# Layer stack with GRU, Mamba, LSTM, attention and mixture-of-experts stages

A Trainium2 kernel in raw Bass, and a series of changes to it. Each change is traced through the code, then its result is given.

The kernel keeps `X` and `G`, 32 blocks of 128 steps, in SBUF and works on them stage by stage. Each `Stage` call queues one instruction on an engine and returns a token, and later calls take such tokens as waits; these tokens are what orders the engines. `run` steps generator lanes in turn, so a `yield` in a lane decides how the lanes' instructions interleave in the queues. In the Mamba stage a convolution lane on PSUM banks 6 and 7 fills three rotating buffers, handed over through `cvready` and `cvfree`. Two workers, on banks 0 to 2 and 3 to 5, take alternate units of four blocks, and `decay` prepares each block one ahead.

## The inputs

The reference program's inputs, by name, type and shape:

~~~text
x: float32 [32, 128, 128]
cond_1024: float32 [32, 128]
L0_cond_W_z: float32 [128, 128]
L0_cond_U_z: float32 [128, 128]
L0_cond_C_z: float32 [128, 128]
L0_cond_b_z: float32 [128]
L0_cond_W_r: float32 [128, 128]
L0_cond_U_r: float32 [128, 128]
L0_cond_C_r: float32 [128, 128]
L0_cond_b_r: float32 [128]
L0_cond_W: float32 [128, 128]
L0_cond_U: float32 [128, 128]
L0_cond_C: float32 [128, 128]
L0_cond_b: float32 [128]
L0_attn_W_in: float32 [128, 648]
L0_attn_conv_w: float32 [384, 16]
L0_attn_conv_b: float32 [384]
L0_attn_dt_bias: float32 [8]
L0_attn_A_log: float32 [8]
L0_attn_D: float32 [8]
L0_attn_init_states: float32 [8, 32, 64]
L0_attn_norm_w: float32 [256]
L0_attn_W_out: float32 [256, 128]
L0_attn_W_nl: float32 [128, 128]
L0_attn_b_nl: float32 [128]
L0_cond2_WQ_w: float32 [128, 1024]
L0_cond2_WQ_b: float32 [1024]
L0_cond2_WK_w: float32 [128, 1024]
L0_cond2_WK_b: float32 [1024]
L0_cond2_WV_w: float32 [128, 1024]
L0_cond2_WV_b: float32 [1024]
L0_cond2_WO_w: float32 [1024, 128]
L0_cond2_WO_b: float32 [128]
L0_ffn_router_kernel_DE: float32 [128, 8]
L0_ffn_kernel_gating_EDF: float32 [8, 128, 256]
L0_ffn_kernel_up_EDF: float32 [8, 128, 256]
L0_ffn_kernel_down_EFD: float32 [8, 256, 128]
L1_cond_Wx: float32 [128, 512]
L1_cond_Wh: float32 [128, 512]
L1_cond_b: float32 [512]
L1_attn_wq: float32 [128, 128]
L1_attn_bq: float32 [128]
L1_attn_wk: float32 [128, 128]
L1_attn_bk: float32 [128]
L1_attn_wv: float32 [128, 128]
L1_attn_bv: float32 [128]
L1_attn_wo: float32 [128, 128]
L1_attn_bo: float32 [128]
L1_attn_rel_bias: float32 [32, 16]
L1_cond2_Wx: float32 [128, 512]
L1_cond2_Wh: float32 [128, 512]
L1_cond2_b: float32 [512]
L1_ffn_sw1: float32 [128, 256]
L1_ffn_sw2: float32 [128, 256]
L1_ffn_sw3: float32 [256, 128]
L1_ffn_ew1: float32 [8, 128, 256]
L1_ffn_ew2: float32 [8, 128, 256]
L1_ffn_ew3: float32 [8, 256, 128]
L1_ffn_rw: float32 [128, 8]
L1_ffn_rb: float32 [8]
~~~

## The kernel

This version passes the check below. Parts that the changes do not touch are left out, as marked.

~~~python
import concourse.bass as bass
from concourse import mybir
from contextlib import ExitStack
F32 = mybir.dt.float32
BF16 = mybir.dt.bfloat16
ALU = mybir.AluOpType
ACT = mybir.ActivationFunctionType
AX = mybir.AxisListType
class Tok:
    def __init__(self, sem, step):
        self.sem, self.step, self.used, self.value = sem, step, False, None
class Counter:
    def __init__(self, prog, name):
        self.h = prog.ctx.enter_context(prog.nc.semaphore(name))
        self.count = 0
class Prog:
    ENG = ("tensor", "scalar", "vector", "gpsimd", "sync")
    def __init__(self, nc, ctx):
        self.nc, self.ctx = nc, ctx
        self.q = {e: [] for e in self.ENG}
    def sb(self, name, shape, dt=F32):
        return self.ctx.enter_context(self.nc.sbuf_tensor(name, shape, dt))
    def bank(self, name):
        return self.ctx.enter_context(self.nc.psum_tensor(name, [128, 512], F32))
    def counter(self, name):
        return Counter(self, name)
# ... lines 27 to 29 left out
        def take(w):
            if isinstance(w, (list, tuple)):
                for x in w:
                    take(x)
            elif w is not None:
                w.used = True
                flat.append(w)
# ... lines 37 to 66 left out
class Stage:
    def __init__(self, p, name):
        self.p, self.name, self.c, self.latest = p, name, {}, {}
    def put(self, eng, fn, waits):
        if eng not in self.c:
            self.c[eng] = self.p.counter(f"s_{self.name}_{eng}")
        t = self.latest[eng] = self.p.put(eng, self.c[eng], fn, waits)
        return t
    def end(self):
        return list(self.latest.values())
    def mm(self, out, lhsT, rhs, start, stop, *waits):
        return self.put("tensor", lambda e: e.matmul(out, lhsT, rhs, start=start, stop=stop, skip_group_check=True), waits)
    def tr(self, out, in_, ident, *waits):
        return self.put("tensor", lambda e: e.transpose(out, in_, ident), waits)
    def act(self, out, in_, func, *waits, bias=0.0, scale=1.0):
        return self.put("scalar", lambda e: e.activation(out, in_, func, bias=bias, scale=scale), waits)
    def actsum(self, out, in_, func, total, *waits):
        return self.put("scalar", lambda e: e.activation(out, in_, func, accum_out=total), waits)
    def tt(self, out, a, b, op, *waits, eng="vector"):
        return self.put(eng, lambda e: e.tensor_tensor(out, a, b, op), waits)
    def ts(self, out, a, s1, s2, op0, op1, *waits, eng="vector"):
        if op1 is None:
            return self.put(eng, lambda e: e.tensor_scalar(out, a, s1, None, op0), waits)
        return self.put(eng, lambda e: e.tensor_scalar(out, a, s1, s2, op0, op1), waits)
    def stt(self, out, a, s, b, op0, op1, *waits):
        return self.put("vector", lambda e: e.scalar_tensor_tensor(out=out, in0=a, scalar=s, in1=b, op0=op0, op1=op1), waits)
    def cp(self, out, a, *waits, eng="vector"):
        return self.put(eng, lambda e: e.tensor_copy(out, a), waits)
    def red(self, out, a, op, *waits):
        return self.put("vector", lambda e: e.tensor_reduce(out, a, axis=AX.X, op=op), waits)
    def recip(self, out, a, *waits):
        return self.put("vector", lambda e: e.reciprocal(out, a), waits)
    def memset(self, out, v, *waits, eng="gpsimd"):
        return self.put(eng, lambda e: e.memset(out, v), waits)
    def sel(self, out, in_, op, fill, base, pattern, cm, *waits):
        return self.put("gpsimd", lambda e: e.affine_select(out=out, in_=in_, compare_op=op, fill=fill, base=base,
                                                            pattern=pattern, channel_multiplier=cm), waits)
def run(*lanes):
    lanes = [list(x) if isinstance(x, tuple) else [x, 1] for x in lanes]
    while lanes:
        for l in list(lanes):
            for _ in range(l[1]):
                try:
                    next(l[0])
                except StopIteration:
                    lanes.remove(l)
                    break
NB, T, D = 32, 128, 128
N = NB * T
def bc(ap, axis, n):
    a = ap.unsqueeze(axis)
    shape = list(a.shape)
    shape[axis] = n
    return a.broadcast_to(shape)
def program(nc, I, out, only=None, dbg=None):
    ctx = ExitStack()
    with ctx:
        p = Prog(nc, ctx)
        K = Kernel(p, I, out)
        K.consts()
        if only is None:
            K.all()
        else:
            K.one(only, dbg)
        p.emit()
class Kernel:
    def __init__(self, p, I, out):
        self.p, self.I, self.out = p, I, out
        sb = p.sb
        self.X = sb("X", [128, NB, T])
        self.G = sb("G", [128, NB, T])
        self.bank = [p.bank(f"B{i}") for i in range(8)]
        self.tX = None
        self.tG = None
        self.ndma = 0
        self.open = []
        self.moefree = None
        self.cattfree = None
        self.final = False
        self.cout = p.counter('s_out')
        self.tGfree = None
        self.work = sb("work", [128, 78 * 256])
        self.moew = sb("moew", [128, 27 * 256])
        self.catt = sb("catt", [128, 36 * 256])
        self.wfree = []
        self.NT = 5
        self.CY = 4
        self.WY = 2
        self.lag1, self.lag2 = 12, 1
    def area(self, base, shape, dt=F32):
        n = 1
        for s in shape[1:]:
            n *= s
        words = n if dt == F32 else (n + 1) // 2
        t, at = base
        assert at + words <= t.shape[1], (at, words, t.shape)
        base[1] = at + words
        v = t[0:shape[0], at:at + words]
        if dt != F32:
            v = v.bitcast(dt)
        if len(shape) == 3:
            v = v.rearrange("p (a b) -> p a b", b=shape[2])
        elif len(shape) == 4:
            v = v.rearrange("p (a b c) -> p a b c", b=shape[2], c=shape[3])
        return v
    def load(self, dst, src, *waits, eng="sync", counter=None):
        if counter is None:
            self.ndma += 1
            counter = self.p.counter(f"s_ld{self.ndma}")
        return self.p.put(eng, counter, lambda e: e.dma_start(dst, src), waits, 16)
    def loads(self, pairs, *waits, eng="sync"):
        self.ndma += 1
        c = self.p.counter(f"s_ld{self.ndma}")
        for d, s in pairs:
            t = self.load(d, s, *waits, eng=eng, counter=c)
        return t
    def consts(self):
        p, I = self.p, self.I
        S = self.S0 = Stage(p, "const")
        sb = p.sb
        self.ident = sb("ident", [128, 128])
        self.identb = sb("identb", [128, 128], BF16)
        t = S.memset(self.ident[:], 0.0)
        self.tI = S.sel(self.ident[:], self.ident[:], ALU.not_equal, 1.0, 0, [[-1, 128]], 1, t)
        self.tIb = S.cp(self.identb[:], self.ident[:], self.tI, eng="gpsimd")
        self.tri = sb("tri", [128, 128])
        self.triq = sb("triq", [128, 128])
        self.low = sb("low", [128, 128])
        self.ones = sb("ones", [128, 128])
        t1 = S.memset(self.ones[:], 1.0)
        t = S.sel(self.tri[:], self.ones[:], ALU.is_ge, 0.0, 0, [[1, 128]], -1, t1)
        t2 = S.sel(self.low[:], self.ones[:], ALU.is_gt, 0.0, 0, [[-1, 128]], 1, t1)
        t3 = S.ts(self.triq[:], self.tri[:], 0.25, None, ALU.mult, None, t, eng="gpsimd")
        self.tTri = t3
        self.cond = sb("condt", [32, 128])
        self.condT = sb("condT", [128, 32])
        self.condT2 = sb("condT2", [128, 32])
        tl = self.load(self.cond[:], I["cond_1024"])
        B = self.bank[0]
        t = S.tr(B[:, 0:32], self.cond[:], self.ident[0:32, 0:32], tl, self.tI)
        self.tcond = S.act(self.condT[:], B[:, 0:32], ACT.Copy, t)
        self.tcond2 = S.act(self.condT2[:], B[:, 0:32], ACT.Copy, t, scale=2.0)
# ... lines 209 to 216 left out
    def load_x(self):
        S, I = self.S0, self.I
# ... lines 219 to 225 left out
        for u in range(8):
            B = self.bank[2 + u % 4]
            for j in range(4):
                t = S.tr(B[:, j * 128:(j + 1) * 128], xt[:, 4 * u + j, :], self.ident[:], tok[u // 2], self.tI, cur.get(u % 4))
            dst = self.X[:, 4 * u:4 * u + 4, :].rearrange("p b t -> p (b t)")
            if u % 2:
# ... lines 232 to 236 left out
    def gru(self, banks=(6, 7), zbanks=(4, 5)):
        p, I = self.p, self.I
        S = Stage(p, "gru")
        gw, gb = self.gw, self.gb
        V = p.sb("gV", [128, 3, 32])
# ... lines 242 to 245 left out
        B = self.bank[banks[0]]
# ... lines 247 to 259 left out
        def pre(q):
            BR, BZ = self.bank[banks[q % 2]], self.bank[zbanks[q % 2]]
            R3 = BR[:, 0:256].rearrange("p (s g b) -> p s g b", s=4, g=2)
            Z3 = BZ[:, 0:128].rearrange("p (s b) -> p s b", s=4)
            xq = self.X[:, :, 4 * q:4 * q + 4].rearrange("p b s -> p s b")
            S.mm(BR[:, 0:256].rearrange("p (s c) -> p s c", s=4), self.ident[:],
                 bc(V[:, 1:3, :].rearrange("p g b -> p (g b)"), 1, 4), True, False, tV, self.tI, free[q % 2])
            S.mm(Z3, self.ident[:], bc(V[:, 0, :], 1, 4), True, False)
            yield
            for out, g in ((R3[:, :, 0, :], 1), (R3[:, :, 1, :], 2), (Z3, 0)):
                S.mm(out, gw[:, g, :], xq, False, False, tw, self.tX)
                if g:
                    yield
# ... lines 273 to 278 left out
        for t in range(T):
# ... lines 280 to 282 left out
            B, BZ = self.bank[banks[q]], self.bank[zbanks[q]]
# ... lines 284 to 303 left out
    def lstm(self, li, banks=(6, 7), obanks=(4, 5)):
        p, I = self.p, self.I
        S = Stage(p, f"lstm{li}")
# ... lines 307 to 338 left out
        def pre(q):
            BF, BO = self.bank[banks[q % 2]], self.bank[obanks[q % 2]]
            F3 = BF[:, 0:384].rearrange("p (s g b) -> p s g b", s=4, g=3)
            O3 = BO[:, 0:128].rearrange("p (s b) -> p s b", s=4)
            xq = self.X[:, :, 4 * q:4 * q + 4].rearrange("p b s -> p s b")
            S.mm(F3[:, :, 0:2, :], b3[0:68, :], ind[0:68, :, 0:2, :], True, False, tb, free[q % 2])
            S.mm(F3[:, :, 2, :], b3[0:68, :], ind[0:68, :, 3, :], False, False)
            S.mm(O3, b3[0:68, :], ind[0:68, :, 2, :], True, False)
            for out, g in ((F3[:, :, 0, :], 0), (F3[:, :, 1, :], 1), (F3[:, :, 2, :], 3), (O3, 2)):
                S.mm(out, lw[:, g, :], xq, False, False, tw, self.tX)
                yield
        yield
# ... lines 351 to 355 left out
        for t in range(T):
# ... lines 357 to 359 left out
            B, BO = self.bank[banks[q]], self.bank[obanks[q]]
# ... lines 361 to 379 left out
    def mmh(self, S, B, o, w, h, *waits):
        for j in range(0, 128, 32):
            t = S.mm(B[j:j + 32, o:o + 32], w[:, j:j + 32], h, False, True, *waits)
        return t
    def half3(self, S):
        if not hasattr(self, "h3"):
            self.h3 = self.p.sb("h3", [4, 1])
            t = self.S0.memset(self.h3[:], 0.5)
            self.thalf = self.S0.sel(self.h3[:], self.h3[:], ALU.not_equal, 1.0, -3, [[0, 1]], 1, t)
        return self.h3[:]
    def mamba_prep(self):
        p, I = self.p, self.I
        sb = p.sb
        S = Stage(p, "mprep")
# ... lines 394 to 402 left out
        self.dcol = sb("dcol", [128, 2])
        self.dg = sb("dg", [128, 2, 128])
        self.h0 = sb("h0", [128, 2, 64])
        self.h0T = sb("h0T", [64, 256])
# ... lines 407 to 425 left out
        for c in range(2):
            t = S.ts(self.dg[:, c, :], self.ident[:], self.dcol[:, c:c + 1], None, ALU.mult, None, t, self.tI)
        self.tap = self.area([self.moew, 0], [128, 3 * self.NT, 128])
        for c in range(3):
            for k in range(self.NT):
                tg = S.ts(self.tap[:, c * self.NT + k, :], self.ident[:], self.cw[:, c, k:k + 1], None, ALU.mult, None,
                          ld, self.tI)
        t = [t, tg]
        B = self.bank[1]
        for c in range(2):
            tm = S.tr(B[0:64, c * 128:c * 128 + 128], self.h0[:, c, :], self.ident[:], ld, self.tI)
        t2 = S.act(self.h0T[:], B[0:64, 0:256], ACT.Copy, tm, scale=0.5)
        t3 = S.act(self.alog[:], self.alog[:], ACT.Exp, ld)
# ... lines 439 to 441 left out
    def mamba_dt(self, bs=range(NB)):
        p = self.p
        S = Stage(p, "mdt")
# ... lines 445 to 452 left out
        B = self.bank[0]
        s = slice(n0, n0 + n)
        P = B[:, 0:8 * n].rearrange("p (b h) -> p b h", h=8)
# ... lines 456 to 475 left out
        P2 = B[:, 256:256 + 8 * n].rearrange("p (b h) -> p b h", h=8)
        tm = S.mm(P2, self.tri[:], a, True, True, t, self.tTri)
        t2 = S.act(self.ec[:, s, :], P2, ACT.Exp, tm)
        self.tdt = [t, t2]
    def mamba(self, bs=range(NB), workers=2):
        self.mamba_dt(bs)
        w = [self.work, 0]
        units = [list(bs)[i:i + 4] for i in range(0, len(bs), 4)]
        self.cvb = [self.area(w, [128, 3, 512]) for _ in range(3)]
        self.c0b = [self.area(w, [128, 512]) for _ in range(3)]
        self.cvready, self.cvfree = {}, {}
        gens = [self.mamba_conv(units, w)]
        gens += [self.mamba_worker(k, units, w) for k in range(workers)]
        self.done = []
        return gens
    def mamba_conv(self, units, w):
        S = Stage(self.p, "mconv")
        self.open.append(S)
        ar = lambda *s, dt=F32: self.area(w, list(s), dt)
        XP = [ar(128, 4, 144) for _ in range(3)]
        th = [ar(128, 512) for _ in range(2)]
        NT = self.NT
        BI, BT = self.bank[6], self.bank[7]
# ... lines 499 to 503 left out
        for u, un in enumerate(units):
            while u >= 3 and u - 3 not in self.cvfree:
                yield
            Gu = self.G[:, un[0]:un[0] + 4, :].rearrange("p b t -> p (b t)")
            cv, C0 = self.cvb[u % 3], self.c0b[u % 3]
            fcv = self.cvfree.get(u - 3, self.wfree)
            tks = []
            for c in range(3):
# ... lines 512 to 515 left out
                for k in range(NT):
                    t = S.mm(BT[:], self.tap[:, c * NT + k, :], X[:, :, 1 + k:129 + k], k == 0, k == NT - 1, tx, fT)
                acc = cv[:, c, :].rearrange("p (b t) -> p b t", b=4)
                fT = t = S.act(cv[:, c, :], BT[:], ACT.Identity, t, fcv, bias=self.cb[:, c:c + 1])
                if pend:
                    pend()
                yield
                th2 = [t, t]
                for k in range(NT, 16):
                    for i in range(2):
                        b2 = slice(2 * i, 2 * i + 2)
                        th2[i] = S.stt(acc[:, b2, :], X[:, b2, 1 + k:129 + k], self.cw[:, c, k:k + 1], acc[:, b2, :],
                                       ALU.mult, ALU.add, th2[i])
                    if (k - NT) % self.CY == self.CY - 1:
                        yield
                t = th2
                fX[n % 3] = t
                def silu(t=t, c=c, th_=th_, n=n, cv=cv, C0=C0, u=u, tks=tks, fcv=fcv):
                    ta = S.act(th_, cv[:, c, :], ACT.Tanh, t, fth[n % 2], scale=0.5)
                    if c < 2:
                        t1 = S.stt(cv[:, c, :], th_, 1.0, cv[:, c, :], ALU.add, ALU.mult, ta)
                    else:
                        t1 = S.stt(C0[0:64, :], th_[64:128, :], 1.0, cv[64:128, c, :], ALU.add, ALU.mult, ta, fcv)
                        t1 = S.stt(cv[0:64, c, :], th_[0:64, :], 1.0, cv[0:64, c, :], ALU.add, ALU.mult, ta)
                    fth[n % 2] = t1
                    tks.append(t1)
                    if c == 2:
                        self.cvready[u] = tks
# ... lines 544 to 548 left out
    def mamba_worker(self, wk, units, w):
        p = self.p
        S = Stage(p, f"mamba{wk}")
        self.open.append(S)
        ar = lambda *s, dt=F32: self.area(w, list(s), dt)
        B0, B1, B2 = self.bank[3 * wk:3 * wk + 3]
        wc = [self.catt, wk * 3072]
        E = [self.area(wc, [128, 8, 128]) for _ in range(2)]
        zt = [self.area(wc, [128, 256]) for _ in range(2)]
        xdt = ar(128, 256)
        cbm = ar(128, 128)
        y4 = ar(128, 4, 256)
        sq = ar(128, 256)
        ss = ar(128, 4)
        yT = ar(128, 2, 512)
        tm1 = ar(128, 512)
        fb = [[self.tdt, self.wfree], [self.tb1, self.wfree], self.wfree]
        tE = tY = None
        tyT = ttm = trs = t_yT = tss = None
        fE, fz = [None, None], [None, None]
        seq = [b for u in range(wk, len(units), 2) for b in units[u]]
        ahead = {}
        def decay(n):
            b, k = seq[n], n % 2
            e, z = E[k], zt[k]
            ef = e.rearrange("p h t -> p (h t)")
            t = S.tt(e, bc(self.tri[:], 1, 8), bc(self.adt[:, b, :], 2, 128), ALU.mult, self.tdt, fE[k], eng="gpsimd")
            yield
            t1 = S.mm(B1[:], self.low[:], ef[:, 0:512], True, True, t, fb[1])
            t2 = S.mm(B2[:], self.low[:], ef[:, 512:1024], True, True, fb[2])
            e1 = S.act(ef[:, 0:512], B1[:], ACT.Exp, t1)
            e2 = S.act(ef[:, 512:1024], B2[:], ACT.Exp, t2)
            fb[1], fb[2] = e1, e2
            yield
            t = S.mm(B1[:, 0:256], self.G[:, b, :], self.win[:, 0:256], True, True, fb[1])
            t = S.act(z, B1[:, 0:256], ACT.Tanh, t, fz[k], scale=0.5)
            fb[1] = tz = S.stt(z, z, 1.0, B1[:, 0:256], ALU.add, ALU.mult, t)
            ahead[n] = [e1, e2, tz]
            yield
        for _ in decay(0):
            yield
        n = -1
        for _ in range(self.lag1 * wk):
            yield
        for u in range(wk, len(units), 2):
            un = units[u]
            while u not in self.cvready:
                yield
            tth = [self.cvready[u], self.wfree]
            cv, C0 = self.cvb[u % 3], self.c0b[u % 3]
            ub = slice(un[0], un[0] + 4)
            Gu = self.G[:, ub, :].rearrange("p b t -> p (b t)")
            for j, b in enumerate(un):
                ts_ = slice(j * 128, j * 128 + 128)
                n += 1
                nxt = decay(n + 1) if n + 1 < len(seq) else iter(())
                e, k = E[n % 2], n % 2
                e1, e2, tz = ahead.pop(n)
                S.mm(B2[:, 256:384], cv[0:64, 2, ts_], C0[0:64, ts_], True, True, tth, fb[2])
                for c in range(2):
                    t = S.tr(B2[:, c * 128:c * 128 + 128], cv[:, c, ts_], self.ident[:], tth, self.tI)
                tcbm = S.tt(cbm[:], B2[:, 256:384], self.triq[:], ALU.mult, t, tE, self.tTri)
                txd = S.tt(xdt[:].rearrange("p (h q) -> p h q", h=8), B2[:, 0:256].rearrange("p (h q) -> p h q", h=8),
                           bc(self.dth[:, b, :], 2, 32), ALU.mult, t, tY)
                fb[2] = [tcbm, txd]
                next(nxt, None)
                tE = S.tt(e, e, bc(cbm[:], 1, 8), ALU.mult, e1, e2, tcbm, eng="gpsimd")
                yield
                next(nxt, None)
                yield
                for c in range(2):
                    S.mm(B0[:, c * 128:c * 128 + 128], cv[:, c, ts_], self.dg[:, c, :], c == 0, False, fb[0])
                S.mm(B0[:, 256:512], C0[0:64, ts_], self.h0T[:], False, False)
                yield
                next(nxt, None)
                for h in range(8):
                    for r in range(0, 128, 32):
                        t = S.mm(B0[r:r + 32, h * 32:h * 32 + 32], e[:, h, r:r + 32], xdt[:, h * 32:h * 32 + 32],
                                 False, True, tE, txd)
                fE[k] = tY = t
                y = y4[:, j, :]
                y3 = y.rearrange("p (h q) -> p h q", h=8)
                t = S.tt(y3, B0[:, 256:512].rearrange("p (h q) -> p h q", h=8), bc(self.ec[:, b, :], 2, 32), ALU.mult,
                         t, self.tdt, t_yT)
                t = S.tt(y, y, B0[:, 0:256], ALU.add, t)
                fb[0] = t
                fz[k] = t_y = S.tt(y, y, zt[k], ALU.mult, t, tz)
                tss = S.actsum(sq[:], y, ACT.Square, ss[:, j:j + 1], t_y, trs, tss)
                yield
            self.cvfree[u] = tY
            t = S.ts(ss[:], ss[:], 1 / 256, 4e-5, ALU.mult, ALU.add, tss)
            t = S.recip(ss[:], ss[:], t)
            t = S.act(ss[:], ss[:], ACT.Sqrt, t)
            for j in range(4):
                trs = S.ts(y4[:, j, :], y4[:, j, :], ss[:, j:j + 1], None, ALU.mult, None, t, t_y)
            yield
            yield
            for h in range(2):
                for j in (2 * h, 2 * h + 1):
                    for c in range(2):
                        t = S.tr(B2[:, (j % 2) * 256 + c * 128:(j % 2) * 256 + c * 128 + 128], y4[:, j, c * 128:c * 128 + 128],
                                 self.ident[:], trs, fb[2])
                t_yT = t
                fb[2] = S.act(yT[:, :, h * 256:h * 256 + 256].rearrange("p c (j t) -> p j c t", j=2),
                              B2[:].rearrange("p (j c t) -> p j c t", j=2, c=2), ACT.Copy, t, tyT)
            t = fb[2]
            yield
            for c in range(2):
                tw_ = S.mm(B0[:], self.wout[:, c, :], yT[:, c, :], c == 0, c == 1, t, fb[0], self.tmw)
            tyT = tw_
            t1 = S.act(tm1[:], B0[:], ACT.Square, tw_, ttm)
            t1 = S.ts(tm1[:], tm1[:], 1.0, None, ALU.add, None, t1)
            yield
            t1 = S.recip(tm1[:], tm1[:], t1)
            t1 = S.act(tm1[:], tm1[:], ACT.Sqrt, t1)
            for _ in range(self.WY):
                yield
            t1 = S.tt(tm1[:], tm1[:], B0[:], ALU.mult, t1)
            fb[0] = t1
            yield
            t2 = S.mm(B1[:], self.wnl[:], tm1[:], True, True, t1, fb[1])
            ttm = t2
            Xu = self.X[:, ub, :].rearrange("p b t -> p (b t)")
            t3 = S.stt(Xu, B1[:], self.bnl[:], Xu, ALU.add, ALU.add, t2, self.tX)
            fb[1] = t3
            t4 = S.tt(Xu, Xu, Gu, ALU.add, t3, eng="gpsimd")
            self.done.append(t4)
            yield
    def cond2_prep(self, banks=(0, 1)):
        p, I = self.p, self.I
        S = Stage(p, "cprep")
        ca = [self.catt, 0]
        ar = lambda *s, dt=F32: self.area(ca, list(s), dt)
        self.WQ, self.WK, self.WO = ar(128, 8, 128), ar(128, 8, 128), ar(128, 8, 128)
        self.ckc = ar(128, 2, 8)
        self.bo = ar(128, 1)
        self.Gak = ar(128, NB, 16)
        self.cak = ar(128, NB, 16)
        self.avo = ar(16, NB, 128)
        w = [self.work, 78 * 256 - 20 * 256]
        WV = self.area(w, [128, 8, 128])
        akb = self.area(w, [128, 8, 2, 32])
        avb = self.area(w, [128, 8, 2, 32])
        wqT = self.area(w, [128, 8, 128])
        bqb = self.area(w, [128, 8, 128])
        avt = self.area([self.work, w[1] - 1024], [64, 8, 128])
        bv = p.sb("cbv", [128, 8])
        self.blk = p.sb("blk", [128, 2])
        self.selc = p.sb("selc", [48, 16, 64], BF16)
        self.wprep = None
        W = lambda n: I[n].rearrange("k (c m) -> k c m", c=8)
        col = lambda n: I[n].rearrange("(c p) -> p c", p=128)
        ld = self.loads([(self.WQ, W("L0_cond2_WQ_w")), (self.WK, W("L0_cond2_WK_w")), (WV, W("L0_cond2_WV_w")),
                         (self.WO, I["L0_cond2_WO_w"].rearrange("(c p) n -> p c n", p=128)),
                         (self.bo, I["L0_cond2_WO_b"].rearrange("(p o) -> p o", o=1))] +
                        [(d[:, c:c + 1], I[n][c * 128:c * 128 + 128].rearrange("(p o) -> p o", o=1))
                         for c in range(8) for d, n in ((self.ckc[:, 0, :], "L0_cond2_WQ_b"),
                                                        (self.ckc[:, 1, :], "L0_cond2_WK_b"), (bv, "L0_cond2_WV_b"))],
                        self.wfree, eng="scalar")
        z = S.memset(akb, 0.0, self.wfree)
        z2 = S.memset(avb, 0.0, self.wfree)
        t = S.sel(self.blk[:], self.ones[:, 0:2], ALU.is_ge, 0.0, 0, [[-64, 2]], 1, self.tI, self.tIb, self.tTri)
        self.tblk = S.sel(self.blk[:], self.blk[:], ALU.is_ge, 0.0, 63, [[64, 2]], -1, t)
        t = S.memset(self.selc[:], 0.0)
        for part in range(3):
            t = S.sel(self.selc[:], self.selc[:], ALU.not_equal, 1.0, -16 * part, [[-1, 16], [0, 64]], 1, t)
        self.tsel = t
        B0, B1 = self.bank[banks[0]], self.bank[banks[1]]
        for c in range(8):
            S.mm(B0[:, c * 32:c * 32 + 32], self.WK[:, c, :], self.condT[:], True, True, ld, self.tcond, self.wfree)
            t = S.mm(B0[:, 256 + c * 32:288 + c * 32], WV[:, c, :], self.condT[:], True, True)
        for c in range(8):
            for i in range(2):
                r = slice(64 * i, 64 * i + 64)
                t1 = S.act(akb[r, c, i, :], B0[r, c * 32:c * 32 + 32], ACT.Identity, t, z, bias=self.ckc[r, 1, c:c + 1])
                t1 = S.act(avb[r, c, i, :], B0[r, 256 + c * 32:288 + c * 32], ACT.Identity, t, z2, bias=bv[r, c:c + 1])
        f0 = t1
        f1 = None
        for g in range(2):
            for i in range(4):
                t = S.tr(B1[:, i * 128:i * 128 + 128], self.WQ[:, 4 * g + i, :], self.ident[:], ld, self.tI, f1, self.wfree)
            f1 = S.act(wqT[:, 4 * g:4 * g + 4, :].rearrange("p c m -> p (c m)"), B1[:], ACT.Copy, t)
        tb = S.cp(bqb, bc(self.ckc[:, 0, :], 2, 128), ld)
        for c in range(8):
            t = S.mm(B0[:, c * 64:c * 64 + 64], wqT[:, c, :], akb[:, c].rearrange("p i b -> p (i b)"), True, True, f0, f1)
        t2 = S.act(self.Gak.rearrange("p b (c i) -> p c i b", c=8), B0[:].rearrange("p (c i b) -> p c i b", c=8, i=2),
                   ACT.Copy, t)
        for c in range(8):
# ... lines 737 to 740 left out
        for g in range(2):
            Bk = (B0, B1)[g]
            for i in range(4):
                c = 4 * g + i
# ... lines 745 to 752 left out
    def cond2(self, bs=range(NB), workers=2):
        w = [self.work, 0]
        units = [list(bs)[i:i + 4] for i in range(0, len(bs), 4)]
        self.done = []
        return [self.cond2_worker(k, units[k::workers], w) for k in range(workers)]
    def cond2_worker(self, wk, units, w):
        S = Stage(self.p, f"cond2{wk}")
# ... lines 760 to 762 left out
        KP = ar(128, 8, 4, 130)
# ... lines 764 to 767 left out
        R = ar(128, 64, 4)
        A = ar(128, 4 * 3, 48, dt=BF16)
        AT = ar(48, 3, 512, dt=BF16)
# ... lines 771 to 782 left out
        for un in units:
# ... lines 784 to 786 left out
            for i, b in enumerate(un):
                for r in range(0, 128, 32):
                    t = S.mm(S3[r:r + 32, i, :, 0], self.X[:, b, r:r + 32], self.Gak[:, b, :], i == 0, False,
                             fs, self.tcw, self.tX)
            for c in range(8):
# ... lines 792 to 804 left out
                for j in range(3):
                    for i in range(4):
                        for r in range(0, 128, 32):
                            ts = S.mm(S3[r:r + 32, i, 2 * c:2 * c + 2, j + 1],
                                      pr[xs[j]][:, i * 128 + r:i * 128 + r + 32], self.blk[:], False, False,
                                      tp[j], self.tblk)
                    fpr[xs[j]] = ts
# ... lines 812 to 832 left out
            for i in range(4):
                t1 = S.tr(Bs[0:16, i * 128:i * 128 + 128], Sv[:, i, 0, :], self.ident[:], t, self.tI)
            ta0 = S.act(a0, Bs[0:16, :], ACT.Copy, t1, ta0)
            fs = ta0
            for j in range(3):
                Bt = (Bq, Bq, Bk)[j][:].bitcast(BF16)
                o = (0, 512, 0)[j]
                for i in range(4):
                    t1 = S.tr(Bt[0:48, o + i * 128:o + i * 128 + 128], Av[:, i, j, :, :].rearrange("p q h -> p (q h)"),
                              self.identb[:], tA, self.tIb, fq if j < 2 else fk)
                if j == 1:
# ... lines 844 to 848 left out
            for i, b in enumerate(un):
                to = S.mm(Bs[:, i * 128:i * 128 + 128], self.avo[:, b, :], a0[:, i * 128:i * 128 + 128], i == 0, False,
                          ta0, fs)
            tex = to
            n = 0
            late = []
            def wo(c, av, t):
                def go():
                    nonlocal to
                    fatt[c % 2] = to = S.mm(Bs[:], self.WO[:, c, :], av, False, c == 7, t)
                return go
            for c in range(8):
                prods, xs = [], []
                for j in range(3):
                    x = (x + 1) % 5
                    xs.append(x)
                    Bb = (Bq, Bk)[n % 2]
                    fb = (fq, fk)[n % 2]
                    t1 = S.mm(Bb[:], self.selc[:, 2 * c:2 * c + 2, :].rearrange("p h d -> p (h d)"), AT[:, j, :], True, True,
                              tAT_r, self.tsel, fb)
                    tAT = t1
                    t2 = S.tt(pr[x].rearrange("p (b t) -> p b t", b=4), Bb[:].rearrange("p (b t) -> p b t", b=4),
# ... lines 871 to 897 left out
    def moe_load(self, li):
        I, w = self.I, [self.moew, 0]
        E = 8 + li
# ... lines 901 to 915 left out
    def moe_route(self, li, bs, bank, w):
        p = self.p
        S = Stage(p, f"route{li}")
# ... lines 919 to 921 left out
        if not hasattr(self, "rev"):
# ... lines 923 to 925 left out
            self.selw = p.sb("selw", [24, 8, 128], BF16)
            t = self.S0.memset(self.selw[:], 0.0, self.tI)
            for part in range(3):
                t = self.S0.sel(self.selw[:], self.selw[:], ALU.not_equal, 1.0, -8 * part, [[-1, 8], [0, 128]], 1, t)
# ... lines 930 to 933 left out
        WT = ar(24, n * 128, dt=BF16)
        B = self.bank[bank]
        P = B[:, 0:8 * n].rearrange("p (b e) -> p b e", e=8)
# ... lines 937 to 977 left out
        for i0 in range(0, n, 8):
            for i in range(8):
                tm = S.tr(Bb[0:24, i * 128:i * 128 + 128], Wp[:, i0 + i, :], self.identb[:], t, self.tIb, f)
            f = S.act(WT[:, i0 * 128:i0 * 128 + 1024], Bb[0:24, :], ACT.Copy, tm)
        self.tWT = [f]
        return WT
    def moe(self, li, bs=range(NB), banks=(0, 1, 2, 3, 4, 5)):
        if li and not self.final:
            self.final = True
        self.moe_load(li)
        self.done = []
        return [self.moe_lane(li, bs, banks)]
    def moe_lane(self, li, bs, banks):
        w = [self.work, 0]
        ar = lambda *s, dt=F32: self.area(w, list(s), dt)
        WT = self.moe_route(li, bs, banks[5], w)
        yield
        S = Stage(self.p, f"moe{li}")
# ... lines 996 to 1002 left out
        BG, BU = banks[0:2], banks[2:4]
        BW, BO = self.bank[banks[4]], self.bank[banks[5]]
# ... lines 1005 to 1012 left out
        E = 8 + li
# ... lines 1014 to 1016 left out
        def down(pv):
# ... lines 1018 to 1022 left out
            if last:
# ... lines 1024 to 1027 left out
                else:
                    fO = t2 = S.tt(ot, Xu, BO[:], ALU.add, t, self.tX, tot)
                    for i in range(4):
                        t3 = S.tr(BO[:, i * 128:i * 128 + 128], ot[:, i * 128:i * 128 + 128], self.ident[:], t2, self.tI)
                    tot = t3
                    fO = S.act(og, BO[:], ACT.Copy, t3, self.done[-1] if self.done else None)
                    self.done.append(self.load(self.out[un[0]:un[0] + 4].rearrange("b t d -> t b d"),
                                               og.rearrange("p (b d) -> p b d", b=4), fO, counter=self.cout))
        for u, un in enumerate(units):
            ub = slice(un[0], un[0] + 4)
            Gu = self.G[:, ub, :].rearrange("p b t -> p (b t)")
            for e in range(E):
# ... lines 1040 to 1045 left out
                for fc in range(2):
                    i = k % 2
                    G_, U_ = self.bank[BG[i]], self.bank[BU[i]]
# ... lines 1049 to 1066 left out
    def attn_prep(self, bank=0, waits=None):
        p, I = self.p, self.I
        S = Stage(p, "aprep")
# ... lines 1070 to 1088 left out
        B = self.bank[bank]
        for i in range(4):
            t = S.tr(B[:, i * 128:i * 128 + 128], raw[:, i, :], self.ident[:], ld, self.tI, waits, self.tcond)
        for i in range(4):
            f = S.act(self.awT[i], B[:, i * 128:i * 128 + 128], ACT.Copy, t)
# ... lines 1094 to 1128 left out
    def attn(self, bs=range(NB), workers=2):
        w = [self.work, 0]
        self.scr = [[self.p.nc.dram_tensor(f"scr{k}{i}", [128, 3, 256], BF16, kind="Internal").ap() for i in range(2)]
                    for k in range(workers)]
        units = [list(bs)[i:i + 2] for i in range(0, len(bs), 2)]
        self.done = []
        return [self.attn_worker(k, units[k::workers], w) for k in range(workers)]
    def attn_worker(self, wk, units, w):
        S = Stage(self.p, f"attn{wk}")
# ... lines 1138 to 1145 left out
        Q = ar(51, 16, 256, dt=BF16)
        Kt = ar(51, 16, 256, dt=BF16)
        V = ar(128, 2 * 16, 96)
# ... lines 1149 to 1152 left out
        P = [ar(128, 4, 128) for _ in range(2)]
# ... lines 1154 to 1163 left out
        def pv(i, g, k, te):
            def go():
                nonlocal tpv, to
                for h in range(4):
                    hh = 4 * g + h
                    t = S.mm(B2[:, hh * 9:hh * 9 + 96], P[k][:, h, :], V[:, 16 * i + hh, :], hh == 0, True,
                             te, tV, tone2, f[2])
                fP[k] = t
                if g == 3:
                    tpv = t
                    O = B2[:, 0:144].rearrange("p (h d) -> p h d", h=16)
                    t = S.recip(rc, O[:, :, 8], tpv, to)
                    t = S.tt(o.rearrange("p (h d) -> p h d", h=16), O[:, :, 0:8], bc(rc, 2, 8), ALU.mult, t, to)
                    to = t1 = S.tr(B2[:, 256:384], o, self.ident[:], t)
                    f[2] = S.act(oT[:, i * 128:i * 128 + 128], B2[:, 256:384], ACT.Copy, t1, toT)
            return go
        B0, B1, B2 = banks
        for _ in range(12 * wk):
            yield
        for un in units:
            ub = slice(un[0], un[0] + 2)
            Gu = self.G[:, ub, :].rearrange("p b t -> p (b t)")
            B0, B1, B2 = banks
            t1 = S.mm(B0[:, 0:256], self.awT[0], Gu, True, True, f[0], self.tG, self.taw)
            t1 = S.mm(B0[:, 256:512], self.awT[1], Gu, True, True)
            t2 = None
            for i, b in enumerate(un):
                t2 = S.mm(B1[:, i * 128:i * 128 + 128], self.G[:, b, :], self.awT[2], True, True, f[1])
            for i in range(2):
                ta = S.act(q32[i], B0[:, 256 * i:256 * i + 256], ACT.Identity, t1, tQ, toT, bias=self.ab[:, i:i + 1],
                           scale=0.5 * (8 ** -0.5 if i == 0 else 1.0))
                pa = parts[i]
# ... lines 1196 to 1276 left out
        def go(gens):
            run(*gens)
            e = [s.end() for s in self.open]
            self.open = []
            return e
# ... lines 1282 to 1323 left out
def host_consts():
    import numpy as np
    oh = np.zeros((32, 512), np.float32)
    for j in range(255):
        oh[bucket(j - 127), j] = 1.0
        oh[bucket(j - 127), 256 + 254 - j] = 1.0
    return {"onehot": oh}
def bucket(n):
    import numpy as np
    if n < 16:
        return max(n, 0)
    v = np.log(np.float32(n) / np.float32(16)).astype(np.float32) / np.float32(np.log(128 / 16)) * np.float32(16)
    return min(16 + int(v), 31)
_INS = ['x', 'cond_1024', 'L0_cond_W_z', 'L0_cond_U_z', 'L0_cond_C_z', 'L0_cond_b_z', 'L0_cond_W_r', 'L0_cond_U_r',
# ... lines 1338 to 1345 left out
def kernel(**inputs):
# ... lines 1347 to 1354 left out
    for name, v in data.items():
        a = _np.ascontiguousarray(v)
        arrays[f"in_{name}"] = a
        args[name] = nc.dram_tensor(f"in_{name}", a.shape, _mybir.dt.from_np(a.dtype), kind="ExternalInput").ap()
    out = nc.dram_tensor("out_0", (NB, T, D), F32, kind="ExternalOutput").ap()
# ... lines 1360 to 1363 left out
~~~

## The check

Each version is built for the chip and then run in the instruction-level simulator with its race detector on. The run must end, and the outputs must be finite and agree with the reference within bounds. A version can fail by a data race (a PSUM bank conflict among them), a semaphore race, a deadlock, NaN or inf, wrong values, a read of memory that it has not written, or a refusal by the build. The simulator fills memory that was never written with NaN and refuses most reads of bytes that still belong to an earlier tile.

## Change 1, to the kernel above

~~~diff
--- before.py
+++ after.py
@@ -658,14 +658,11 @@
             tyT = tw_
             t1 = S.act(tm1[:], B0[:], ACT.Square, tw_, ttm)
             t1 = S.ts(tm1[:], tm1[:], 1.0, None, ALU.add, None, t1)
-            yield
             t1 = S.recip(tm1[:], tm1[:], t1)
             t1 = S.act(tm1[:], tm1[:], ACT.Sqrt, t1)
-            for _ in range(self.WY):
-                yield
+            yield
             t1 = S.tt(tm1[:], tm1[:], B0[:], ALU.mult, t1)
             fb[0] = t1
-            yield
             t2 = S.mm(B1[:], self.wnl[:], tm1[:], True, True, t1, fb[1])
             ttm = t2
             Xu = self.X[:, ub, :].rearrange("p b t -> p (b t)")
~~~

The change removes the yield before the reciprocal, the `self.WY` loop and the yield before the `self.wnl` matmul in `mamba_worker`, leaving one yield before the multiply of `tm1`. Two things are to be checked: whether every step on `tm1` and `B0` is ordered by a token whatever the lanes' interleaving, and whether the `self.wnl` matmul writes `B1` only after its last reader in `fb[1]`.

The two `self.wout` matmuls write `B0` after waiting on `fb[0]`, and `tw_` is the second; the Trainium skill's TensorE page states that matmuls complete in program order. The Square waits on `tw_` and on `ttm`, the earlier unit's matmul that read `tm1`. The add, `S.recip`, the Sqrt and the multiply each take the previous step's `t1` as a wait. The multiply is the last reader of `B0`, and `fb[0] = t1` passes it to the next writer. `tm1` and the worker's three banks belong to one worker, so instructions of the other worker or the convolution lane queued in between cannot touch them, with or without a `yield`.

In the worker `B1` is otherwise written only in `decay`. There the second matmul into it waits on `e1`, the Tanh and then `tz` read its result, and `fb[1] = tz`. `decay` has three yields and each block calls `next(nxt, None)` three times, so no `decay` is half done when the unit's tail is queued. The `self.wnl` matmul waits on `t1` and on that `fb[1]`; `t3` waits on `t2` and becomes the next `fb[1]`. Both places hold.

Verdict: it passes the check.

Result: the version passed the check.

## Change 2, on top of change 1

~~~diff
--- before.py
+++ after.py
@@ -150,8 +150,7 @@
         self.catt = sb("catt", [128, 36 * 256])
         self.wfree = []
         self.NT = 5
-        self.CY = 4
-        self.WY = 2
+        self.CY = 3
         self.lag1, self.lag2 = 12, 1
     def area(self, base, shape, dt=F32):
         n = 1
@@ -604,20 +603,19 @@
                 nxt = decay(n + 1) if n + 1 < len(seq) else iter(())
                 e, k = E[n % 2], n % 2
                 e1, e2, tz = ahead.pop(n)
-                S.mm(B2[:, 256:384], cv[0:64, 2, ts_], C0[0:64, ts_], True, True, tth, fb[2])
+                S.mm(B0[:, 256:384], cv[0:64, 2, ts_], C0[0:64, ts_], True, True, tth, fb[0])
                 for c in range(2):
-                    t = S.tr(B2[:, c * 128:c * 128 + 128], cv[:, c, ts_], self.ident[:], tth, self.tI)
-                tcbm = S.tt(cbm[:], B2[:, 256:384], self.triq[:], ALU.mult, t, tE, self.tTri)
-                txd = S.tt(xdt[:].rearrange("p (h q) -> p h q", h=8), B2[:, 0:256].rearrange("p (h q) -> p h q", h=8),
+                    t = S.tr(B0[:, c * 128:c * 128 + 128], cv[:, c, ts_], self.ident[:], tth, self.tI)
+                tcbm = S.tt(cbm[:], B0[:, 256:384], self.triq[:], ALU.mult, t, tE, self.tTri)
+                txd = S.tt(xdt[:].rearrange("p (h q) -> p h q", h=8), B0[:, 0:256].rearrange("p (h q) -> p h q", h=8),
                            bc(self.dth[:, b, :], 2, 32), ALU.mult, t, tY)
-                fb[2] = [tcbm, txd]
                 next(nxt, None)
                 tE = S.tt(e, e, bc(cbm[:], 1, 8), ALU.mult, e1, e2, tcbm, eng="gpsimd")
                 yield
                 next(nxt, None)
                 yield
                 for c in range(2):
-                    S.mm(B0[:, c * 128:c * 128 + 128], cv[:, c, ts_], self.dg[:, c, :], c == 0, False, fb[0])
+                    S.mm(B0[:, c * 128:c * 128 + 128], cv[:, c, ts_], self.dg[:, c, :], c == 0, False, txd, tcbm)
                 S.mm(B0[:, 256:512], C0[0:64, ts_], self.h0T[:], False, False)
                 yield
                 next(nxt, None)
@@ -633,7 +631,7 @@
                 t = S.tt(y, y, B0[:, 0:256], ALU.add, t)
                 fb[0] = t
                 fz[k] = t_y = S.tt(y, y, zt[k], ALU.mult, t, tz)
-                tss = S.actsum(sq[:], y, ACT.Square, ss[:, j:j + 1], t_y, trs, tss)
+                tss = S.actsum(sq[:], y, ACT.Square, ss[:, j:j + 1], t_y, trs)
                 yield
             self.cvfree[u] = tY
             t = S.ts(ss[:], ss[:], 1 / 256, 4e-5, ALU.mult, ALU.add, tss)
@@ -658,11 +656,13 @@
             tyT = tw_
             t1 = S.act(tm1[:], B0[:], ACT.Square, tw_, ttm)
             t1 = S.ts(tm1[:], tm1[:], 1.0, None, ALU.add, None, t1)
+            yield
             t1 = S.recip(tm1[:], tm1[:], t1)
             t1 = S.act(tm1[:], tm1[:], ACT.Sqrt, t1)
             yield
             t1 = S.tt(tm1[:], tm1[:], B0[:], ALU.mult, t1)
             fb[0] = t1
+            yield
             t2 = S.mm(B1[:], self.wnl[:], tm1[:], True, True, t1, fb[1])
             ttm = t2
             Xu = self.X[:, ub, :].rearrange("p b t -> p (b t)")
~~~

The change moves the `cbm` and `xdt` inputs from `B2` to `B0`, makes the `self.dg` matmuls wait on `txd` and `tcbm`, drops `tss` from the `actsum` waits, and alters `CY` and the yields. Two things are to be checked: whether successive `actsum` writes of `sq` are ordered, and whether each write of `B0` follows the last read of what it replaces.

Each `actsum` writes all 256 columns of `sq`. Its waits are now `t_y`, a vector token, and `trs`, from the unit before. In most blocks an order arises on the side: `decay(n + 1)` queues a Tanh behind the earlier Square, `tz` waits for that Tanh, and `t_y` follows `tz` in the vector queue. But `seq` has 16 blocks, and at n = 15 `nxt` is `iter(())`. The newest of the worker's ScalarE steps that the block's waits reach is the Tanh of `decay(15)`, queued in block 14 ahead of block 14's `actsum`.

So in a worker's last unit none of its own waits makes the Square of `j` = 3 wait for that of `j` = 2; in worker 1's, `u = 7`, the other lanes have little left to queue that could order the two on the side. The Trainium skill's ScalarE page says back-to-back ACTIVATEs overlap, so queue order is no completion. No line reads `sq`, so a chip's result would not suffer, but the check refuses the pair.

In `B0`, the `cbm` matmul waits on `fb[0]`, the last reader, and the `self.dg` matmuls wait on `txd` and `tcbm`. That place holds; the two writes of `sq` still race.

Verdict: it fails with a data race.

Result: the version failed with a data race.

~~~text
RaceCondition: Single-core race (core 0)
WRITE(work) without proper synchronization with prior op WRITE(work) which is Activation instruction #654, but this WRITE is only synchronized with Activation instructions through #653.
Prior Instruction I-19060 : ACT Activation wait:S[s_mamba1_vector]>=112 out=[dt.float32@work_set+13508:[[19968, 128], [1, 256]], dt.float32@work_set+13766:[[19968, 128], [1, 1]]] in=[dt.float32@work_set+12996:[[19968, 128], [1, 256]], 0, 1, 0] func=ActivationFunctionType.Square 
Current Instruction I-19062 : ACT Activation wait:S[s_mamba1_vector]>=117 out=[dt.float32@work_set+13508:[[19968, 128], [1, 256]], dt.float32@work_set+13767:[[19968, 128], [1, 1]]] in=[dt.float32@work_set+13252:[[19968, 128], [1, 256]], 0, 1, 0] func=ActivationFunctionType.Square  update:S[s_mamba1_scalar]++1
~~~

## Change 3, on top of change 1

~~~diff
--- before.py
+++ after.py
@@ -150,8 +150,7 @@
         self.catt = sb("catt", [128, 36 * 256])
         self.wfree = []
         self.NT = 5
-        self.CY = 4
-        self.WY = 2
+        self.CY = 3
         self.lag1, self.lag2 = 12, 1
     def area(self, base, shape, dt=F32):
         n = 1
@@ -604,20 +603,19 @@
                 nxt = decay(n + 1) if n + 1 < len(seq) else iter(())
                 e, k = E[n % 2], n % 2
                 e1, e2, tz = ahead.pop(n)
-                S.mm(B2[:, 256:384], cv[0:64, 2, ts_], C0[0:64, ts_], True, True, tth, fb[2])
+                S.mm(B0[:, 256:384], cv[0:64, 2, ts_], C0[0:64, ts_], True, True, tth, fb[0])
                 for c in range(2):
-                    t = S.tr(B2[:, c * 128:c * 128 + 128], cv[:, c, ts_], self.ident[:], tth, self.tI)
-                tcbm = S.tt(cbm[:], B2[:, 256:384], self.triq[:], ALU.mult, t, tE, self.tTri)
-                txd = S.tt(xdt[:].rearrange("p (h q) -> p h q", h=8), B2[:, 0:256].rearrange("p (h q) -> p h q", h=8),
+                    t = S.tr(B0[:, c * 128:c * 128 + 128], cv[:, c, ts_], self.ident[:], tth, self.tI)
+                tcbm = S.tt(cbm[:], B0[:, 256:384], self.triq[:], ALU.mult, t, tE, self.tTri)
+                txd = S.tt(xdt[:].rearrange("p (h q) -> p h q", h=8), B0[:, 0:256].rearrange("p (h q) -> p h q", h=8),
                            bc(self.dth[:, b, :], 2, 32), ALU.mult, t, tY)
-                fb[2] = [tcbm, txd]
                 next(nxt, None)
                 tE = S.tt(e, e, bc(cbm[:], 1, 8), ALU.mult, e1, e2, tcbm, eng="gpsimd")
                 yield
                 next(nxt, None)
                 yield
                 for c in range(2):
-                    S.mm(B0[:, c * 128:c * 128 + 128], cv[:, c, ts_], self.dg[:, c, :], c == 0, False, fb[0])
+                    S.mm(B0[:, c * 128:c * 128 + 128], cv[:, c, ts_], self.dg[:, c, :], c == 0, False, txd, tcbm)
                 S.mm(B0[:, 256:512], C0[0:64, ts_], self.h0T[:], False, False)
                 yield
                 next(nxt, None)
@@ -658,11 +656,13 @@
             tyT = tw_
             t1 = S.act(tm1[:], B0[:], ACT.Square, tw_, ttm)
             t1 = S.ts(tm1[:], tm1[:], 1.0, None, ALU.add, None, t1)
+            yield
             t1 = S.recip(tm1[:], tm1[:], t1)
             t1 = S.act(tm1[:], tm1[:], ACT.Sqrt, t1)
             yield
             t1 = S.tt(tm1[:], tm1[:], B0[:], ALU.mult, t1)
             fb[0] = t1
+            yield
             t2 = S.mm(B1[:], self.wnl[:], tm1[:], True, True, t1, fb[1])
             ttm = t2
             Xu = self.X[:, ub, :].rearrange("p b t -> p (b t)")
~~~

The change moves the `cbm` and `xdt` inputs from `B2` to `B0`, makes the `self.dg` matmuls wait on `txd` and `tcbm`, sets `CY` to 3 and restores two yields. Two things are to be checked: whether every write of `B0` waits for the last reader of its earlier contents, and whether `fb[2]`, no longer set there, still names the last reader of `B2`.

In each block `B0` is filled twice. The product for `cbm` goes to columns 256:384 after a wait on `fb[0]`, which from the second block on is the previous block's add of `B0[:, 0:256]` or, after a unit's tail, the multiply of `tm1`; each is the last reader. The two transposes into 0:256 stand behind it in TensorE's program order. `tcbm` and `txd` wait on `t`, the second transpose. The `self.dg` matmuls wait on both reads before they write 0:256, and the `self.h0T` matmul follows them in program order. The first of them has start set, which clears the bank's bits, so the old product and transposes are not added in.

`B2` now has two kinds of reader: the second exp in `decay`, kept as `fb[2]` through `fb[1], fb[2] = e1, e2`, and the copy into `yT`, assigned to `fb[2]` directly. Its writers, `decay`'s matmul and the transposes of `y4`, both wait on `fb[2]`. The three `next(nxt, None)` calls finish each `decay` before the unit's tail, so the name is current. Both places hold, and `actsum` keeps its wait on `tss`.

Verdict: it passes the check.

Result: the version passed the check.

## Change 4, on top of change 3

~~~diff
--- before.py
+++ after.py
@@ -615,7 +615,7 @@
                 next(nxt, None)
                 yield
                 for c in range(2):
-                    S.mm(B0[:, c * 128:c * 128 + 128], cv[:, c, ts_], self.dg[:, c, :], c == 0, False, txd, tcbm)
+                    S.mm(B0[:, c * 128:c * 128 + 128], cv[:, c, ts_], self.dg[:, c, :], c == 0, False, fb[0])
                 S.mm(B0[:, 256:512], C0[0:64, ts_], self.h0T[:], False, False)
                 yield
                 next(nxt, None)
@@ -631,7 +631,7 @@
                 t = S.tt(y, y, B0[:, 0:256], ALU.add, t)
                 fb[0] = t
                 fz[k] = t_y = S.tt(y, y, zt[k], ALU.mult, t, tz)
-                tss = S.actsum(sq[:], y, ACT.Square, ss[:, j:j + 1], t_y, trs, tss)
+                tss = S.actsum(sq[:], y, ACT.Square, ss[:, j:j + 1], t_y, trs)
                 yield
             self.cvfree[u] = tY
             t = S.ts(ss[:], ss[:], 1 / 256, 4e-5, ALU.mult, ALU.add, tss)
~~~

The change makes the `self.dg` matmuls wait on `fb[0]` in place of `txd` and `tcbm`, and drops `tss` from the waits of `actsum`. Two things are to be checked: whether successive `actsum` writes of `sq` are ordered, and whether the `self.dg` matmuls overwrite `B0` only after the vector reads that produce `cbm` and `xdt` have finished.

Each `actsum` writes the whole of `sq` and now waits only on `t_y` and `trs`. While `decay(n + 1)` exists, its Tanh is queued behind the earlier Square and `tz` waits for it ahead of `t_y`, which orders the pair. At n = 15 `nxt` is empty and none of the worker's own waits reaches the Square of n = 14. This is a fault, but it lies in a worker's sixteenth block.

`tcbm` reads `B0[:, 256:384]` and `txd` reads `B0[:, 0:256]`, both on VectorE, both waiting on `t`, the second transpose. The `self.dg` matmuls write 0:256 of the same bank. Their `fb[0]` is the value the `cbm` matmul already waited on; at n = 0 it is `[self.tdt, self.wfree]`. In between the worker gives TensorE only `decay`'s matmuls into `B1` and `B2`, and none of their waits is `tcbm` or `txd`.

So already at n = 0 of worker 0 TensorE can write `B0` while VectorE reads it for `tcbm`. The Trainium skill's PSUM page makes that a bank collision, even on disjoint columns. `txd` can also find its transposes overwritten. The first block meets this long before n = 15.

Verdict: it fails with a data race.

Result: the version failed with a data race.

~~~text
PsumBankConflict: PSUM bank conflict (core 0): DVE READ(B0) and the earlier PE WRITE(B0) both use PSUM bank 0, partitions 0-31, and nothing orders them: the earlier instruction is PE instruction #1804 and engine DVE is only synchronized with PE instructions through #1800. Two engines may not access one 2048-byte PSUM bank within the same 32-partition quadrant at the same time, reads included and whether or not their bytes overlap (here partitions 0-127 on PE and 0-127 on DVE): the bank is one single-ported RAM per partition and the hardware does not arbitrate. On trn2 the NEFF runs to completion and NRT reports TRAINIUM_NC_ERROR_TYPE_PSUM_COLLISION (NRT_EXEC_COMPLETED_WITH_ERR, code 1004), a colliding read can return corrupted data and a colliding Activation or DVE write is mostly dropped; measured for every pairing of a PE write, an Activation read or write and a DVE read or write in one block, clean across quadrants and across banks. Order the two with a semaphore wait, or put them on different banks. (neuron-cc's scheduler fences such pairs, in a pass concourse does not run; Tile serializes the accesses to each PSUM bank.)
[cut]
~~~

## Change 5, to the kernel above

~~~diff
--- before.py
+++ after.py
@@ -642,7 +642,6 @@
             for j in range(4):
                 trs = S.ts(y4[:, j, :], y4[:, j, :], ss[:, j:j + 1], None, ALU.mult, None, t, t_y)
             yield
-            yield
             for h in range(2):
                 for j in (2 * h, 2 * h + 1):
                     for c in range(2):
~~~

The change removes one of the two yields between the scaling of `y4` by `ss` and the transposes of `y4` into `B2` in `mamba_worker`. Two things are to be checked: whether the transposes wait through `trs` and `fb[2]` for all of `y4` and for `B2`'s last reader, and whether `cvready` and `cvfree` order the reuse of `cvb` and `c0b` under the new interleaving.

The four scalings of `y4` wait on the Sqrt, whose chain starts from `tss`; each `actsum` waits on the one before, so all four Squares have read `y4` by then. The scalings are queued with no `yield` among them, and `trs` is the fourth on VectorE's strict FIFO queue. Every transpose waits on `trs` and `fb[2]`. After `j` = 3 `fb[2]` is `e2` of the next `decay`, or `[tcbm, txd]` where `nxt` is empty; each names the last readers of `B2`. The second half waits on the first half's copy, since the `S.act` into `yT` sets `fb[2]`.

`self.cvfree[u] = tY` is assigned above the removed `yield`. `tY` is the last matmul of the unit's last block; it follows every matmul and transpose of the unit that reads `cv` or `C0`, and TensorE completes matmuls in program order. From `u` = 3 on the convolution lane steps on only once `u - 3` is in `cvfree`, and it passes that token as `fcv` to the first write of each third of `cv`, which the later writes there follow, and to the write of `C0`. The worker in turn takes `cvready[u]` as `tth`. One round fewer shifts queue positions and leaves each of these waits in place.

Verdict: it passes the check.

Result: the version passed the check.
